# A change to a kernel

A Trainium2 kernel in Tile. Each change is traced through the code before it is run; then its result is given, and at the end why.

## The inputs

From the reference program:

~~~python
kernel_name = 'mk_seq_postln_d2_jaxref_r4_4921a9'
~~~

The reference program's inputs, by name, type and shape:

~~~text
L0_attn_x: float32 [8, 512, 256]
L0_attn_conv_w: float32 [3, 256, 4]
L0_attn_conv_b: float32 [3, 256]
L0_attn_wr_w: float32 [3, 256, 256]
L0_attn_wr_b: float32 [3, 256]
L0_attn_wi_w: float32 [3, 256, 256]
L0_attn_wi_b: float32 [3, 256]
L0_attn_log_a: float32 [3, 256]
L0_attn_wo_w: float32 [3, 256, 256]
L0_attn_norm_w: float32 [3, 256]
L0_attn_norm_out_w: float32 [256]
L0_ffn_Wg: float32 [256, 8]
L0_ffn_W1: float32 [8, 256, 512]
L0_ffn_W2: float32 [8, 512, 256]
L1_attn_Wq: float32 [256, 256]
L1_attn_Wk: float32 [256, 256]
L1_attn_Wv: float32 [256, 256]
L1_attn_rel_table: float32 [511, 16]
L1_attn_gamma: float32 [256]
L1_attn_beta: float32 [256]
L1_ffn_router_w: float32 [256, 16]
L1_ffn_router_b: float32 [16]
L1_ffn_w1: float32 [16, 256, 512]
L1_ffn_b1: float32 [16, 512]
L1_ffn_w2: float32 [16, 512, 256]
L1_ffn_b2: float32 [16, 256]
~~~

## The kernel

This version passes the check below.

~~~python
import math
from contextlib import ExitStack
import numpy as np
import concourse.bass as bass
import concourse.tile as tile
from concourse import mybir
from concourse.masks import make_identity
F32 = mybir.dt.float32
I32 = mybir.dt.int32
AF = mybir.ActivationFunctionType
ALU = mybir.AluOpType
AX = mybir.AxisListType
PSUM = bass.MemoryType.PSUM
P = 128
B, S, D = 8, 512, 256
T = B * S
NC = T // P
DC = D // P
NL, KCONV = 3, 4
F = 512
FC = F // P
E0, E1, TOPK = 8, 16, 4
CAP = T // E0
H, HD, HP = 16, 16, 32
LN_EPS, RMS_EPS, ATT_EPS = 1e-5, 1e-6, 1e-3
LOG_LO, CUM_LO = math.log(1e-7), -80.0
CB, WRB, WIB, LA, NRM, NPAR = 4, 5, 6, 7, 8, 9
RW = D + E1 + 4
LT = T + P
NT0 = (T + E0 * (P - 1)) // P
NT1 = (T * TOPK + E1 * (P - 1)) // P
NW = 4
WPK = DC * F + FC * D + FC + E1
def layernorm(nc, pool, dst, src, n, eps, name):
    st = pool.tile([P, n, 6], F32, tag=f"ln_st{n}", name=f"st_{name}")
    mv = pool.tile([P, n, 2], F32, tag=f"ln_mv{n}", name=f"mv_{name}")
    rs = pool.tile([P, n], F32, tag=f"ln_rs{n}", name=f"rs_{name}")
    for c in range(n):
        nc.vector.bn_stats(st[:, c, :], src[:, c, :])
    for c in range(n):
        nc.vector.bn_aggr(mv[:, c, :], st[:, c, :])
    nc.scalar.activation(rs, mv[:, :, 1], AF.Sqrt, bias=eps)
    nc.vector.reciprocal(rs, rs)
    for c in range(n):
        nc.vector.tensor_scalar(
            dst[:, c, :], src[:, c, :], mv[:, c, 0:1], rs[:, c : c + 1],
            ALU.subtract, ALU.mult,
        )
def transpose_tokens(nc, psum, tag, ident, xT, x_tok, group):
    for dc in range(DC):
        ps = psum.tile([P, 4 * P], F32, tag=tag, name=f"tp_{group}_{dc}")
        for j in range(4):
            nc.tensor.transpose(
                ps[:, j * P : (j + 1) * P],
                x_tok[:, group * 4 + j, dc * P : (dc + 1) * P],
                ident,
            )
        dst = xT[:, dc, group * 4 * P : (group + 1) * 4 * P]
        if dc == 0:
            nc.vector.tensor_copy(dst, ps)
        else:
            nc.scalar.copy(dst, ps)
def recurrent_layers(tc, x_tok, xT, ident, eps6, eps5, a):
    nc = tc.nc
    NB = 2
    W = NB * S
    NCH = W // P
    with ExitStack() as ctx:
        wp = ctx.enter_context(tc.tile_pool(name="rw", bufs=1))
        big = ctx.enter_context(tc.tile_pool(name="rbig", bufs=2))
        sm = ctx.enter_context(tc.tile_pool(name="rsm", bufs=2))
        psA = ctx.enter_context(tc.tile_pool(name="rpsA", bufs=2, space=PSUM))
        psB = ctx.enter_context(tc.tile_pool(name="rpsB", bufs=2, space=PSUM))
        psT = ctx.enter_context(tc.tile_pool(name="rpsT", bufs=2, space=PSUM))
        par = wp.tile([P, NL, DC, NPAR], F32, name="par")
        nc.sync.dma_start(par, a["par"])
        for q in range(T // W):
            nc.sync.dma_start(
                xT[:, :, q * W : (q + 1) * W],
                a["xT"][:, q * W : (q + 1) * W].rearrange("(dc p) t -> p dc t", p=P),
            )
        w = {}
        for n in ("wr", "wi", "wo"):
            w[n] = wp.tile([P, NL, DC, D], F32, name=n)
            for l in range(NL):
                nc.scalar.dma_start(
                    w[n][:, l], a[n][l].rearrange("(dc p) o -> p dc o", p=P)
                )
        nwb = wp.tile([P, D], F32, name="nwb")
        nc.scalar.dma_start(nwb, a["nw_last"].partition_broadcast(P))
        nob = wp.tile([P, D], F32, name="nob")
        nc.scalar.dma_start(nob, a["nw_out"].partition_broadcast(P))
        for q in range(T // W):
            nc.sync.dma_start(
                x_tok[:, q * NCH : (q + 1) * NCH, :],
                a["x"][q * W : (q + 1) * W, :].rearrange("(c p) d -> p c d", p=P),
            )
        ones = wp.tile([P, 1], F32, name="ones")
        nc.vector.memset(ones, 1.0)
        hb = wp.tile([P, NL, DC, 2], F32, name="hb")
        nc.vector.tensor_scalar_mul(hb, par[:, :, :, WRB : WIB + 1], 0.5)
        la = par[:, :, :, LA]
        sp = wp.tile([P, NL, DC], F32, name="sp")
        lin = wp.tile([P, NL, DC], F32, name="lin")
        nc.vector.tensor_scalar(sp, la, -1.0, 20.0, ALU.mult, ALU.min)
        nc.vector.tensor_scalar(lin, la, -1.0, -20.0, ALU.mult, ALU.add)
        nc.vector.tensor_scalar_max(lin, lin, 0.0)
        nc.scalar.activation(sp, sp, AF.Exp)
        nc.scalar.activation(sp, sp, AF.Ln, bias=ones)
        nc.vector.tensor_add(sp, sp, lin)
        nc.vector.tensor_scalar_max(sp, sp, 1e-30)
        neg4 = wp.tile([P, NL, DC], F32, name="neg4")
        pos4 = wp.tile([P, NL, DC], F32, name="pos4")
        neg8 = wp.tile([P, NL, DC], F32, name="neg8")
        mlim = wp.tile([P, NL, DC], F32, name="mlim")
        clim = wp.tile([P, NL, DC], F32, name="clim")
        nc.vector.tensor_scalar_mul(neg4, sp, -4.0)
        nc.vector.tensor_scalar_mul(pos4, sp, 4.0)
        nc.vector.tensor_scalar_mul(neg8, sp, -8.0)
        nc.vector.reciprocal(mlim, neg4)
        nc.vector.tensor_scalar_mul(clim, mlim, CUM_LO)
        nc.vector.tensor_scalar_mul(mlim, mlim, LOG_LO)
        for l in range(NL):
            for q in range(T // W):
                tg = f"{l}_{q}"
                xc = big.tile([P, DC, W], F32, tag="xc", name=f"xc_{tg}")
                for dc in range(DC):
                    src = xT[:, dc, q * W : (q + 1) * W].rearrange("p (b t) -> p b t", b=NB)
                    dst = xc[:, dc, :].rearrange("p (b t) -> p b t", b=NB)
                    nc.vector.tensor_scalar(
                        dst, src, par[:, l, dc, 3:4], par[:, l, dc, CB : CB + 1],
                        ALU.mult, ALU.add,
                    )
                    for s in range(1, KCONV):
                        nc.vector.scalar_tensor_tensor(
                            dst[:, :, s:], src[:, :, : S - s], par[:, l, dc, 3 - s : 4 - s],
                            dst[:, :, s:], ALU.mult, ALU.add,
                        )
                R = big.tile([P, DC, W], F32, tag="R", name=f"R_{tg}")
                I = big.tile([P, DC, W], F32, tag="I", name=f"I_{tg}")
                for g, (wn, dst) in enumerate((("wr", R), ("wi", I))):
                    for oc in range(DC):
                        ps = psA.tile([P, W], F32, tag="gate", name=f"gate_{tg}_{g}_{oc}")
                        for n in range(W // 512):
                            for dc in range(DC):
                                nc.tensor.matmul(
                                    ps[:, n * 512 : (n + 1) * 512],
                                    w[wn][:, l, dc, oc * P : (oc + 1) * P],
                                    xc[:, dc, n * 512 : (n + 1) * 512],
                                    start=(dc == 0),
                                    stop=(dc == DC - 1),
                                )
                        nc.scalar.activation(
                            dst[:, oc, :], ps, AF.Tanh, bias=hb[:, l, oc, g : g + 1], scale=0.5
                        )
                Q = big.tile([P, DC, W], F32, tag="Q", name=f"Q_{tg}")
                C = big.tile([P, DC, W], F32, tag="C", name=f"C_{tg}")
                En = big.tile([P, DC, W], F32, tag="E", name=f"E_{tg}")
                for dc in range(DC):
                    nc.vector.tensor_scalar(
                        R[:, dc, :], R[:, dc, :], 1.0, mlim[:, l, dc : dc + 1], ALU.add, ALU.min
                    )
                    nc.scalar.activation(
                        Q[:, dc, :], R[:, dc, :], AF.Exp, scale=neg8[:, l, dc : dc + 1]
                    )
                    for b in range(NB):
                        at = slice(b * S, (b + 1) * S)
                        nc.vector.tensor_tensor_scan(
                            C[:, dc, at], R[:, dc, at],
                            clim[:, l, dc : dc + 1].to_broadcast([P, S]),
                            0.0, ALU.add, ALU.min,
                        )
                    nc.scalar.activation(
                        En[:, dc, :], C[:, dc, :], AF.Exp, scale=pos4[:, l, dc : dc + 1]
                    )
                    nc.scalar.activation(
                        C[:, dc, :], C[:, dc, :], AF.Exp, scale=neg4[:, l, dc : dc + 1]
                    )
                nc.vector.tensor_scalar(Q, Q, 1.0, -1e-6, ALU.subtract, ALU.min)
                nc.scalar.activation(Q, Q, AF.Sqrt, scale=-1.0)
                nc.gpsimd.tensor_mul(Q, Q, En)
                nc.vector.scalar_tensor_tensor(I, I, 1.0, xc, ALU.add, ALU.mult)
                nc.vector.scalar_tensor_tensor(I, I, 0.5, Q, ALU.mult, ALU.mult)
                for dc in range(DC):
                    for b in range(NB):
                        at = slice(b * S, (b + 1) * S)
                        nc.vector.tensor_tensor_scan(
                            En[:, dc, at], ones.to_broadcast([P, S]), I[:, dc, at],
                            0.0, ALU.mult, ALU.add,
                        )
                nc.gpsimd.tensor_mul(En, En, C)
                Y = big.tile([P, NCH, D], F32, tag="Y", name=f"Y_{tg}")
                ss = sm.tile([P, NCH], F32, tag="ss", name=f"ss_{tg}")
                for c in range(0, NCH, 2):
                    ps = psB.tile([P, 2, D], F32, tag="wo", name=f"wo_{tg}_{c}")
                    for j in range(2):
                        for dc in range(DC):
                            nc.tensor.matmul(
                                ps[:, j, :],
                                En[:, dc, (c + j) * P : (c + j + 1) * P],
                                w["wo"][:, l, dc, :],
                                start=(dc == 0),
                                stop=(dc == DC - 1),
                            )
                    nc.vector.tensor_copy(Y[:, c : c + 2, :], ps)
                    for j in range(2):
                        junk = sm.tile([P, D], F32, tag="junk", name=f"junk_{tg}_{c}_{j}")
                        nc.scalar.activation(
                            junk, Y[:, c + j, :], AF.Square, accum_out=ss[:, c + j : c + j + 1]
                        )
                nc.scalar.activation(ss, ss, AF.Sqrt, bias=eps6, scale=1.0 / D)
                nc.vector.reciprocal(ss, ss)
                if l < NL - 1:
                    for c in range(NCH):
                        nc.vector.tensor_scalar_mul(Y[:, c, :], Y[:, c, :], ss[:, c : c + 1])
                    for dc in range(DC):
                        for g in range(NCH // 4):
                            ps = psT.tile([P, 512], F32, tag="tp", name=f"tp_{tg}_{dc}_{g}")
                            for j in range(4):
                                nc.tensor.transpose(
                                    ps[:, j * P : (j + 1) * P],
                                    Y[:, 4 * g + j, dc * P : (dc + 1) * P],
                                    ident,
                                )
                            nc.scalar.mul(
                                xT[:, dc, q * W + g * 512 : q * W + (g + 1) * 512],
                                ps, par[:, l, dc, NRM : NRM + 1],
                            )
                    continue
                ss2 = sm.tile([P, NCH], F32, tag="ss2", name=f"ss2_{tg}")
                for c in range(NCH):
                    nc.vector.scalar_tensor_tensor(
                        Y[:, c, :], Y[:, c, :], ss[:, c : c + 1], nwb, ALU.mult, ALU.mult
                    )
                    junk = sm.tile([P, D], F32, tag="junk", name=f"junk2_{tg}_{c}")
                    nc.scalar.activation(
                        junk, Y[:, c, :], AF.Square, accum_out=ss2[:, c : c + 1]
                    )
                nc.scalar.activation(ss2, ss2, AF.Sqrt, bias=eps6, scale=1.0 / D)
                nc.vector.reciprocal(ss2, ss2)
                for c in range(NCH):
                    nc.vector.scalar_tensor_tensor(
                        Y[:, c, :], Y[:, c, :], ss2[:, c : c + 1], nob, ALU.mult, ALU.mult
                    )
                xs = x_tok[:, q * NCH : (q + 1) * NCH, :]
                nc.gpsimd.tensor_add(xs, xs, Y)
                layernorm(nc, sm, xs, xs, NCH, eps5, tg)
class Lists:
    def __init__(self, tc, ctx, name, E, NT, x_ext, a):
        nc = tc.nc
        self.tc, self.nc, self.name, self.E, self.NT = tc, nc, name, E, NT
        rp = self.rp = ctx.enter_context(tc.tile_pool(name=f"{name}r", bufs=1))
        self.hp = ctx.enter_context(tc.tile_pool(name=f"{name}h", bufs=3))
        self.sm = ctx.enter_context(tc.tile_pool(name=f"{name}s", bufs=2))
        self.psX = ctx.enter_context(tc.tile_pool(name=f"{name}psX", bufs=2, space=PSUM))
        self.psH = ctx.enter_context(tc.tile_pool(name=f"{name}psH", bufs=4, space=PSUM))
        self.psO = ctx.enter_context(tc.tile_pool(name=f"{name}psO", bufs=2, space=PSUM))
        self.dram = ctx.enter_context(
            tc.tile_pool(name=f"{name}d", bufs=1, space=bass.MemoryType.DRAM)
        )
        self.rows = self.dram.tile([E * LT + P, RW], F32, name=f"{name}rows")
        self.written = []
        self.tri = rp.tile([P, P], F32, name=f"{name}tri")
        nc.sync.dma_start(self.tri, a["c_tri"])
        self.iot = rp.tile([P, E], F32, name=f"{name}iot")
        nc.sync.dma_start(self.iot, a["c_iota"][:E].partition_broadcast(P))
        self.pno = rp.tile([P, 1], F32, name=f"{name}pno")
        nc.sync.dma_start(self.pno, a["c_part"])
        self.off = rp.tile([P, E], F32, name=f"{name}off")
        nc.vector.tensor_scalar_mul(self.off, self.iot, float(LT))
        self.ones = rp.tile([P, P], F32, name=f"{name}ones")
        nc.vector.memset(self.ones, 1.0)
        nc.gpsimd.memset(x_ext[:, :, D:], 0.0)
        ids = x_ext[:, :, D + E1 : D + E1 + 1].bitcast(I32)
        nc.gpsimd.iota(ids, pattern=[[1, NC], [0, 1]], base=0, channel_multiplier=NC)
        none = self.none = rp.tile([P, RW], F32, name=f"{name}none")
        nc.gpsimd.memset(none, 0.0)
        nc.gpsimd.iota(
            none[:, D + E1 : D + E1 + 1].bitcast(I32), pattern=[[0, 1]], base=T, channel_multiplier=1
        )
        nc.sync.dma_start(self.rows[E * LT :, :], none)
    def put(self, place, row):
        tc = self.tc
        ins = self.nc.gpsimd.indirect_dma_start(
            out=self.rows[:, :], out_offset=bass.IndirectOffsetOnAxis(ap=place, axis=0),
            in_=row, in_offset=None, bounds_check=self.E * LT - 1, oob_is_err=False,
        ).ins
        tc.declare_no_dep(ins, group=self.name, reason="rows of their own")
        tc.add_to_no_dep_group(self.name, ins)
        self.written.append(ins)
    def close(self, n):
        tc, nc, rp, E, NT, nm = self.tc, self.nc, self.rp, self.E, self.NT, self.name
        NH = -(-NT // P)
        end = rp.tile([P, E], I32, name=f"{nm}end")
        nc.vector.scalar_tensor_tensor(end, n, self.pno, self.off, ALU.add, ALU.add)
        for e in range(E):
            self.put(end[:, e : e + 1], self.none)
        full = rp.tile([P, 1], F32, name=f"{nm}full")
        fence = nc.gpsimd.memset(full, 0.0).ins
        for ins in self.written:
            tc.add_manual_dep(
                fence, ins.name,
                mybir.DependencyInfo(mybir.DependencyClass.Sync, mybir.DependencyReason.DATA),
                reason="the lists are full",
            )
        tc.declare_fence(fence, group=nm)
        nb_i = rp.tile([P, E], I32, name=f"{nm}nb_i")
        nc.vector.tensor_scalar_add(nb_i, n, float(P - 1))
        nc.vector.tensor_single_scalar(nb_i, nb_i, 7, ALU.logical_shift_right)
        nb = rp.tile([P, E], F32, name=f"{nm}nb")
        nc.vector.tensor_copy(nb, nb_i)
        cum = rp.tile([P, E], F32, name=f"{nm}cum")
        nc.vector.tensor_tensor_scan(cum, self.ones[:, :E], nb, 0.0, ALU.mult, ALU.add)
        tab = self.tab = rp.tile([P, NH, 4], I32, name=f"{nm}tab")
        for h in range(NH):
            tno = rp.tile([P, 2], F32, name=f"{nm}tno{h}")
            nc.vector.tensor_scalar_add(tno[:, 0:1], self.pno, float(h * P))
            nc.vector.tensor_scalar_add(tno[:, 1:2], self.pno, float(h * P - NW))
            le = rp.tile([P, E], F32, name=f"{nm}le{h}")
            le2 = rp.tile([P, E], F32, name=f"{nm}le2{h}")
            et = rp.tile([P, 2], F32, name=f"{nm}et{h}")
            blk = rp.tile([P, 1], F32, name=f"{nm}blk{h}")
            nc.vector.tensor_scalar(
                le2, cum, tno[:, 1:2], None, ALU.is_le, ALU.add, accum_out=et[:, 1:2]
            )
            nc.vector.tensor_scalar(
                le, cum, tno[:, 0:1], None, ALU.is_le, ALU.add, accum_out=et[:, 0:1]
            )
            nc.vector.scalar_tensor_tensor(
                le2, le, 1.0, nb, ALU.mult, ALU.mult, accum_out=blk
            )
            nc.vector.tensor_sub(blk, tno[:, 0:1], blk)
            nc.vector.tensor_scalar_mul(blk, blk, float(P))
            nc.vector.scalar_tensor_tensor(blk, et[:, 0:1], float(LT), blk, ALU.mult, ALU.add)
            nc.vector.tensor_scalar_min(tab[:, h, 0:1], blk, float(E * LT))
            nc.vector.tensor_scalar(
                tab[:, h, 1:2], et[:, 0:1], float(P), float(E * P - P), ALU.mult, ALU.min
            )
            nc.vector.tensor_tensor(tab[:, h, 2:3], et[:, 0:1], et[:, 1:2], ALU.not_equal)
    def run(self, ident, w_pack, bias, done):
        nc, rp, hp, E, NT, nm = self.nc, self.rp, self.hp, self.E, self.NT, self.name
        psX, psH, psO = self.psX, self.psH, self.psO
        ws = [rp.tile([P, WPK], F32, name=f"{nm}ws{i}") for i in range(NW)]
        xgs, hTs = {}, {}
        def load(t):
            def value(n, hi):
                return nc.values_load_multi_w_load_instructions(
                    self.tab[t % P : t % P + 1, t // P, n : n + 1],
                    engines=[mybir.EngineType.SP], min_val=0, max_val=hi,
                    skip_runtime_bounds_check_because="clamped where the table is made",
                )[1][0]
            base, wrow = value(0, E * LT), value(1, E * P - P)
            xg = hp.tile([P, RW], F32, tag="xg", bufs=NW + 1, name=f"{nm}xg_{t}")
            nc.sync.dma_start(xg, self.rows[bass.ds(base, P), :])
            w = w_pack.rearrange("e p f -> (e p) f")[bass.ds(wrow, P), :]
            if t < NW:
                nc.sync.dma_start(ws[t % NW], w)
            else:
                nc.sync.dma_start(ws[t % NW], w, cond=value(2, 1))
            xgs[t] = xg
        def turn(t):
            xg = xgs[t]
            ps = psX.tile([P, DC, P], F32, tag="x", name=f"{nm}xp_{t}")
            for dc in range(DC):
                nc.tensor.transpose(ps[:, dc, :], xg[:, dc * P : (dc + 1) * P], ident)
            xq = hp.tile([P, DC, P], F32, tag="xq", name=f"{nm}xq_{t}")
            nc.vector.tensor_copy(xq, ps)
            xgs[t] = (xg, xq)
        def first(t):
            xg, xq = xgs[t]
            w = ws[t % NW]
            hT = hp.tile([P, FC, P], F32, tag="hT", name=f"{nm}hT_{t}")
            for fc in range(FC):
                ps = psH.tile([P, P], F32, tag="h", name=f"{nm}h_{t}_{fc}")
                for dc in range(DC):
                    o = dc * F + fc * P
                    nc.tensor.matmul(
                        ps, w[:, o : o + P], xq[:, dc, :],
                        start=(dc == 0), stop=(dc == DC - 1),
                    )
                o = DC * F + FC * D + fc
                if bias:
                    nc.scalar.activation(hT[:, fc, :], ps, AF.Gelu, bias=w[:, o : o + 1])
                else:
                    nc.scalar.activation(hT[:, fc, :], ps, AF.Gelu)
            hTs[t] = hT
        def second(t):
            xg, _ = xgs.pop(t)
            hT = hTs.pop(t)
            w = ws[t % NW]
            ps = psO.tile([P, D], F32, tag="o", name=f"{nm}o_{t}")
            for fc in range(FC):
                o = DC * F + fc * D
                nc.tensor.matmul(
                    ps, hT[:, fc, :], w[:, o : o + D], start=(fc == 0), stop=(fc == FC - 1)
                )
            done(t, xg, ps, w)
        for t in range(NW):
            load(t)
        turn(0)
        for t in range(NT + 1):
            if t < NT:
                first(t)
            if t + 1 < NT:
                turn(t + 1)
            if t > 0:
                second(t - 1)
                if t + NW - 1 < NT:
                    load(t + NW - 1)
def expert_choice_gates(nc, rp, psR, ident, x_tok_T, a, M, W):
    NS = NC // 2
    wg = rp.tile([P, DC, E0], F32, name="wg")
    nc.sync.dma_start(wg, a["Wg"].rearrange("(dc p) e -> p dc e", p=P))
    blk = rp.tile([P, P], F32, name="blk")
    nc.sync.dma_start(blk, a["c_blk"])
    low = rp.tile([P, P], F32, name="low")
    nc.sync.dma_start(low, a["c_low"])
    lg = psR.tile([P, NC, E0], F32, tag="x", name="lg0")
    for c in range(NC):
        for dc in range(DC):
            nc.tensor.matmul(
                lg[:, c, :], x_tok_T[:, dc, c * P : (c + 1) * P], wg[:, dc, :],
                start=(dc == 0), stop=(dc == DC - 1),
            )
    ex = rp.tile([P, NC, E0], F32, name="ex0")
    st = rp.tile([P, NC], F32, name="st0")
    nc.vector.reduce_max(st, lg, AX.X)
    nc.vector.tensor_sub(ex, lg, st.unsqueeze(2).to_broadcast([P, NC, E0]))
    nc.scalar.activation(ex, ex, AF.Exp)
    nc.vector.reduce_sum(st, ex, AX.X)
    nc.vector.reciprocal(st, st)
    pr = rp.tile([P, 2, E0, NS], F32, name="pr0")
    for jh in range(2):
        nc.vector.tensor_mul(
            pr[:, jh].rearrange("p e s -> p s e"),
            ex.rearrange("p (s j) e -> p j s e", j=2)[:, jh],
            st.rearrange("p (s j) -> p j s", j=2)[:, jh].unsqueeze(2).to_broadcast([P, NS, E0]),
        )
    pt_ps = psR.tile([P, 2 * P], F32, tag="x", name="pt_ps")
    for jh in range(2):
        nc.tensor.transpose(
            pt_ps[:, jh * P : (jh + 1) * P], pr[:, jh].rearrange("p e s -> p (e s)"), ident
        )
    pt = rp.tile([P, 2 * P], F32, name="pt")
    nc.vector.tensor_copy(pt, pt_ps)
    thr = rp.tile([P, 1], I32, name="thr")
    nc.vector.memset(thr, 0)
    for bit in range(29, -1, -1):
        cand = rp.tile([P, 1], I32, tag="cand", bufs=2, name=f"cand{bit}")
        nc.vector.tensor_single_scalar(cand, thr, 1 << bit, ALU.bitwise_or)
        hit = rp.tile([P, 2 * P], F32, tag="hit", bufs=2, name=f"hit{bit}")
        cnt = rp.tile([P, 1], F32, tag="cnt", bufs=2, name=f"cnt{bit}")
        nc.vector.tensor_scalar(
            hit, pt, cand.bitcast(F32), None, ALU.is_ge, ALU.add, accum_out=cnt
        )
        tot = psR.tile([P, 1], F32, tag="x", name=f"tot{bit}")
        nc.tensor.matmul(tot, blk, cnt, start=True, stop=True)
        ge = rp.tile([P, 1], I32, tag="ge", bufs=2, name=f"ge{bit}")
        nc.vector.tensor_single_scalar(ge, tot, float(CAP), ALU.is_ge)
        nc.vector.scalar_tensor_tensor(
            thr, ge, bit, thr, ALU.logical_shift_left, ALU.bitwise_or
        )
    thr_f = thr.bitcast(F32)
    sel = rp.tile([P, 2 * P], F32, name="sel")
    eq = rp.tile([P, 2 * P], F32, name="eq")
    rank = rp.tile([P, 2 * P], F32, name="rank")
    ngt = rp.tile([P, 1], F32, name="ngt")
    left = rp.tile([P, 1], F32, name="left")
    one = rp.tile([P, 1], F32, name="one")
    nc.vector.memset(one, 1.0)
    nc.vector.tensor_scalar(sel, pt, thr_f, None, ALU.is_gt, ALU.add, accum_out=ngt)
    nc.vector.tensor_scalar(eq, pt, thr_f, None, ALU.is_equal)
    nc.vector.tensor_tensor_scan(
        rank, one.to_broadcast([P, 2 * P]), eq, 0.0, ALU.mult, ALU.add
    )
    before = psR.tile([P, 1], F32, tag="x", name="before")
    nc.tensor.matmul(before, blk, ngt, start=True, stop=False)
    nc.tensor.matmul(before, low, rank[:, 2 * P - 1 : 2 * P], start=False, stop=True)
    nc.vector.tensor_scalar(left, before, -1.0, float(CAP), ALU.mult, ALU.add)
    nc.vector.scalar_tensor_tensor(eq, rank, left, eq, ALU.is_le, ALU.mult)
    nc.vector.tensor_add(sel, sel, eq)
    sl_ps = psR.tile([P, 2 * P], F32, tag="x", name="sl_ps")
    for jh in range(2):
        nc.tensor.transpose(
            sl_ps[:, jh * P : (jh + 1) * P], sel[:, jh * P : (jh + 1) * P], ident
        )
    sl = rp.tile([P, 2, E0, NS], F32, name="sl")
    nc.vector.tensor_copy(sl.rearrange("p j e s -> p (j e s)"), sl_ps)
    desc = rp.tile([P, E0, NS], F32, name="desc")
    for e in range(E0):
        nc.vector.memset(desc[:, e, :], float(E0 - e))
    for jh in range(2):
        Sj, Pj = sl[:, jh], pr[:, jh]
        def across(op, src, dst):
            nc.vector.tensor_reduce(dst, src.rearrange("p e s -> p s e"), AX.X, op)
        def spread(v):
            return v.unsqueeze(1).to_broadcast([P, E0, NS])
        top = rp.tile([P, NS], F32, tag="top", bufs=2, name=f"top{jh}")
        wgt = W[:, jh]
        across(ALU.max, Sj, top)
        nc.vector.tensor_sub(Sj, spread(top), Sj)
        nc.vector.scalar_tensor_tensor(Pj, Sj, -4.0, Pj, ALU.mult, ALU.add)
        across(ALU.max, Pj, wgt)
        nc.vector.tensor_tensor(Sj, Pj, spread(wgt), ALU.is_equal)
        nc.vector.tensor_mul(Sj, Sj, desc)
        across(ALU.max, Sj, top)
        nc.vector.tensor_tensor(
            M.rearrange("p (s j) e -> p j e s", j=2)[:, jh], Sj, spread(top), ALU.is_equal
        )
def expert_choice_layer(tc, x_ext, xT, ident, a):
    nc = tc.nc
    x_tok = x_ext[:, :, :D]
    with ExitStack() as ctx:
        L = Lists(tc, ctx, "m0", E0, NT0, x_ext, a)
        rp = L.rp
        res = L.dram.tile([T + P, D], F32, name="res0")
        for g in range(NC // 4):
            transpose_tokens(nc, L.psH, "h", ident, xT, x_tok, g)
        M = rp.tile([P, NC, E0], F32, name="M0")
        expert_choice_gates(
            nc, rp, L.psX, ident, xT, a, M, x_ext[:, :, D].rearrange("p (s j) -> p j s", j=2)
        )
        rk = L.psX.tile([P, NC, E0], F32, tag="x", name="rk0")
        nc.tensor.matmul(rk, L.tri, M, start=True, stop=True)
        tot = L.psX.tile([P, NC, E0], F32, tag="x", name="tot0")
        nc.tensor.matmul(tot, L.ones, M, start=True, stop=True)
        keep = rp.tile([P, E0, NC], F32, name="keep0")
        nc.vector.memset(keep, 1.0)
        nc.vector.memset(keep[:, :, 0:1], 0.0)
        cnt = rp.tile([P, E0, NC], F32, name="cnt0")
        nc.vector.tensor_copy(cnt, tot.rearrange("p c e -> p e c"))
        upto = rp.tile([P, E0, NC], F32, name="upto0")
        nc.vector.tensor_tensor_scan(
            upto.rearrange("p e c -> p (e c)"), keep.rearrange("p e c -> p (e c)"),
            cnt.rearrange("p e c -> p (e c)"), 0.0, ALU.mult, ALU.add,
        )
        n = rp.tile([P, E0], F32, name="n0")
        nc.vector.tensor_copy(n, upto[:, :, NC - 1])
        nc.vector.tensor_sub(cnt, upto, cnt)
        nc.vector.tensor_add(cnt, cnt, L.off.unsqueeze(2).to_broadcast([P, E0, NC]))
        pl = rp.tile([P, NC, E0], F32, name="pl0")
        nc.vector.tensor_add(pl, rk, cnt.rearrange("p e c -> p c e"))
        nc.vector.tensor_mul(pl, pl, M)
        slot = rp.tile([P, NC], I32, name="slot0")
        fs = rp.tile([P, NC], F32, name="fs0")
        nc.vector.reduce_sum(fs, pl, AX.X)
        nc.vector.tensor_copy(slot, fs)
        for c in range(NC):
            L.put(slot[:, c : c + 1], x_ext[:, c, :])
        L.close(n)
        moved = []
        def done(t, row, ps, w):
            z = L.hp.tile([P, D], F32, tag="z", bufs=4, name=f"z_{t}")
            nc.vector.scalar_tensor_tensor(
                z, ps, row[:, D : D + 1], row[:, :D], ALU.mult, ALU.add
            )
            ins = nc.gpsimd.indirect_dma_start(
                out=res[:, :],
                out_offset=bass.IndirectOffsetOnAxis(
                    ap=row[:, D + E1 : D + E1 + 1].bitcast(I32), axis=0
                ),
                in_=z, in_offset=None, bounds_check=T + P - 1, oob_is_err=False,
            )
        L.run(ident, a["w0_pack"], False, done)
        src = res[:T, :].rearrange("(p c) d -> p c d", p=P)
        for g in range(NC // 4):
            nc.sync.dma_start(x_tok[:, g * 4 : (g + 1) * 4, :], src[:, g * 4 : (g + 1) * 4, :])
def attention_layer(tc, x_tok, xT, ident, eps5, eps3, a):
    nc = tc.nc
    NQ = S // P
    VW = HD + 1
    with ExitStack() as ctx:
        wp = ctx.enter_context(tc.tile_pool(name="aw", bufs=1))
        qk = ctx.enter_context(tc.tile_pool(name="aqk", bufs=2))
        pp = ctx.enter_context(tc.tile_pool(name="ap", bufs=10))
        sm = ctx.enter_context(tc.tile_pool(name="as", bufs=2))
        wq = wp.tile([P, DC, H * HP], F32, name="wq")
        nc.sync.dma_start(wq, a["Wq"].rearrange("(dc p) o -> p dc o", p=P))
        wk = wp.tile([P, DC, H * HP], F32, name="wk")
        nc.sync.dma_start(wk, a["Wk"].rearrange("(dc p) o -> p dc o", p=P))
        wv = wp.tile([P, DC, D], F32, name="wv")
        nc.sync.dma_start(wv, a["Wv"].rearrange("(dc p) o -> p dc o", p=P))
        bt = wp.tile([P, 8, P], F32, name="bt")
        nc.sync.dma_start(bt, a["bt"].rearrange("p (i y) -> p i y", i=8))
        gam = wp.tile([P, D], F32, name="gam")
        nc.sync.dma_start(gam, a["gamma"].partition_broadcast(P))
        bet = wp.tile([P, D], F32, name="bet")
        nc.sync.dma_start(bet, a["beta"].partition_broadcast(P))
        krow = wp.tile([P, 1], F32, name="krow")
        nc.sync.dma_start(krow, a["c_krow"])
        V = wp.tile([P, NC, H, VW], F32, name="V")
        AO = wp.tile([P, NC, D], F32, name="AO")
        nc.gpsimd.memset(V[:, :, :, HD : HD + 1], 1.0)
        with ExitStack() as pre:
            psT = pre.enter_context(tc.tile_pool(name="apsT", bufs=3, space=PSUM))
            psV = pre.enter_context(tc.tile_pool(name="apsV", bufs=3, space=PSUM))
            for g in range(NC // 4):
                xs = x_tok[:, g * 4 : (g + 1) * 4, :]
                layernorm(nc, sm, xs, xs, 4, eps5, f"m0_{g}")
                transpose_tokens(nc, psT, "t", ident, xT, x_tok, g)
                for c in range(4 * g, 4 * g + 4, 2):
                    ps = psV.tile([P, 2, D], F32, tag="o", name=f"v_{c}")
                    for j in range(2):
                        for dc in range(DC):
                            nc.tensor.matmul(
                                ps[:, j, :], xT[:, dc, (c + j) * P : (c + j + 1) * P], wv[:, dc, :],
                                start=(dc == 0), stop=(dc == DC - 1),
                            )
                    nc.vector.tensor_copy(
                        V[:, c : c + 2, :, :HD], ps.rearrange("p c (h d) -> p c h d", h=H)
                    )
            for h in range(H):
                bh = sm.tile([P, 7, 8, HD], F32, tag="bh", name=f"bh_{h}")
                y0 = 4 * (15 - h)
                for wdw in range(7):
                    nc.gpsimd.tensor_copy(bh[:, wdw], bt[:, :, y0 + wdw : y0 + wdw + 61 : 4])
                bhf = bh.rearrange("p w i j -> p w (i j)")
                ps = psV.tile([P, NQ, B, HD], F32, tag="o", name=f"bv_{h}")
                for qc in range(NQ):
                    for kc in range(NQ):
                        nc.tensor.matmul(
                            ps[:, qc],
                            bhf[:, 3 + kc - qc, :],
                            V.rearrange("p (b k) h o -> p k b h o", b=B)[:, kc, :, h, :HD],
                            start=(kc == 0),
                            stop=(kc == NQ - 1),
                        )
                for qc in range(NQ):
                    nc.scalar.copy(
                        AO.rearrange("p (b q) o -> p q b o", b=B)[:, qc, :, h * HD : (h + 1) * HD],
                        ps[:, qc],
                    )
        psA = ctx.enter_context(tc.tile_pool(name="apsA", bufs=3, space=PSUM))
        psB = ctx.enter_context(tc.tile_pool(name="apsB", bufs=3, space=PSUM))
        psO = ctx.enter_context(tc.tile_pool(name="apsO", bufs=1, space=PSUM))
        psM = ctx.enter_context(tc.tile_pool(name="apsM", bufs=1, space=PSUM))
        po = psO.tile([P, S], F32, name="po")
        nc.vector.memset(po, 0.0)
        nmx = [wp.tile([P, NQ, 4, HP], F32, name=f"nmx{i}") for i in range(2)]
        for t in nmx:
            nc.gpsimd.memset(t, 0.0)
        units = [(b, g) for b in range(B) for g in range(H // 4)]
        qTs, kTs, qAs, pes = {}, {}, {}, {}
        def proj(u, n):
            b, g = units[u]
            wt = (wq, wk)[n]
            ps = psM.tile([P, S], F32, tag="m", name=f"qk_{u}_{n}")
            for dc in range(DC):
                nc.tensor.matmul(
                    ps, wt[:, dc, g * P : (g + 1) * P], xT[:, dc, b * S : (b + 1) * S],
                    start=(dc == 0), stop=(dc == DC - 1),
                )
            if n == 0:
                qTs[u] = qk.tile([P, S], F32, tag="qT", name=f"qT_{u}")
                nc.scalar.mul(qTs[u], ps, D ** -0.5)
            else:
                kTs[u] = qk.tile([P, S], F32, tag="kT", bufs=3, name=f"kT_{u}")
                nc.scalar.activation(kTs[u], ps, AF.Identity, bias=krow)
        def scores(u, i):
            qc, pair = i // 2, i % 2
            for h4 in (2 * pair, 2 * pair + 1):
                r = slice(h4 * HP, (h4 + 1) * HP)
                ps = psA.tile([P, S], F32, tag="s", name=f"s_{u}_{i}_{h4}")
                nc.tensor.matmul(
                    ps, qTs[u][r, qc * P : (qc + 1) * P], kTs[u][r, :], start=True, stop=True
                )
                nc.vector.tensor_reduce(
                    nmx[u % 2][:, qc, h4, HD : HD + 1], ps, AX.X, ALU.max, negate=True
                )
        def maxima(u):
            ps = psM.tile([P, S], F32, tag="m", name=f"mx_{u}")
            for qc in range(NQ):
                nc.tensor.transpose(
                    ps[:, qc * P : (qc + 1) * P],
                    nmx[u % 2][:, qc].rearrange("p h r -> p (h r)"), ident,
                )
            qAs[u] = qk.tile([P, S], F32, tag="qA", name=f"qA_{u}")
            nc.vector.tensor_add(qAs[u], qTs[u], ps)
        def expo(u, i):
            kc, pair = i // 2, 1 - i % 2
            for h4 in (2 * pair, 2 * pair + 1):
                r = slice(h4 * HP, (h4 + 1) * HP)
                ps = psB.tile([P, S], F32, tag="t", name=f"t_{u}_{i}_{h4}")
                nc.tensor.matmul(
                    ps, kTs[u][r, kc * P : (kc + 1) * P], qAs[u][r, :], start=True, stop=True
                )
                pes[u, kc, h4] = pp.tile([P, S], F32, tag="pe", name=f"pe_{u}_{kc}_{h4}")
                nc.scalar.activation(pes[u, kc, h4], ps, AF.Exp)
        def weigh(u, kc):
            b, g = units[u]
            for h4 in range(4):
                nc.tensor.matmul(
                    po[h4 * HP : h4 * HP + VW, :], V[:, b * NQ + kc, 4 * g + h4, :],
                    pes.pop((u, kc, h4)), start=(kc == 0), stop=(kc == NQ - 1),
                )
        def finish(u):
            b, g = units[u]
            oT = qk.tile([P, S], F32, tag="oT", name=f"oT_{u}")
            nc.scalar.copy(oT, po)
            ps = psM.tile([P, NQ, 4, HP], F32, tag="m", name=f"ot_{u}")
            for qc in range(NQ):
                nc.tensor.transpose(
                    ps[:, qc].rearrange("p h r -> p (h r)"), oT[:, qc * P : (qc + 1) * P], ident
                )
            den = sm.tile([P, NQ * 4], F32, tag="den", name=f"den_{u}")
            psf = ps.rearrange("p q h r -> p (q h) r")
            nc.vector.reciprocal(den, psf[:, :, HD])
            on = sm.tile([P, NQ, 4, HD], F32, tag="on", name=f"on_{u}")
            nc.vector.tensor_mul(
                on.rearrange("p q h d -> p (q h) d"), psf[:, :, :HD],
                den.unsqueeze(2).to_broadcast([P, NQ * 4, HD]),
            )
            dst = AO[:, b * NQ : (b + 1) * NQ, g * 4 * HD : (g + 1) * 4 * HD]
            nc.gpsimd.tensor_add(dst, dst, on.rearrange("p q h d -> p q (h d)"))
        U = len(units)
        proj(0, 0)
        proj(0, 1)
        for t in range(8 * U + 24):
            u, i = divmod(t, 8)
            if 0 <= u < U:
                scores(u, i)
            v, j = divmod(t - 10, 8)
            if 0 <= v < U:
                expo(v, j)
            v, j = divmod(t - 12, 8)
            if 0 <= v < U and j % 2 == 0:
                weigh(v, j // 2)
            if i == 0 and 0 <= u - 1 < U:
                maxima(u - 1)
            if i in (5, 6) and u + 1 < U:
                proj(u + 1, i - 5)
            v, j = divmod(t - 12 - 7, 8)
            if 0 <= v < U and j == 0:
                finish(v)
        for g in range(NC // 8):
            ao = AO[:, g * 8 : (g + 1) * 8, :]
            xs = x_tok[:, g * 8 : (g + 1) * 8, :]
            layernorm(nc, sm, ao, ao, 8, eps3, f"ao_{g}")
            nc.vector.tensor_mul(ao, ao, gam.unsqueeze(1).to_broadcast([P, 8, D]))
            nc.gpsimd.tensor_add(xs, xs, bet.unsqueeze(1).to_broadcast([P, 8, D]))
            nc.vector.tensor_add(xs, xs, ao)
            layernorm(nc, sm, xs, xs, 8, eps5, f"ax_{g}")
def token_choice_layer(tc, x_ext, xT, ident, eps5, a, out):
    nc = tc.nc
    G = 8
    x_tok = x_ext[:, :, :D]
    with ExitStack() as ctx:
        L = Lists(tc, ctx, "m1", E1, NT1, x_ext, a)
        rp, hp, sm, psX, psH, psO, iot = L.rp, L.hp, L.sm, L.psX, L.psH, L.psO, L.iot
        gp = ctx.enter_context(tc.tile_pool(name="m1g", bufs=2))
        acc = [L.dram.tile([T + P, D], F32, name=f"acc{i}") for i in range(2)]
        wr = rp.tile([P, DC, E1], F32, name="wr1")
        nc.sync.dma_start(wr, a["router_w"].rearrange("(dc p) e -> p dc e", p=P))
        rb = rp.tile([P, E1], F32, name="rb1")
        nc.sync.dma_start(rb, a["router_b"].partition_broadcast(P))
        b2 = rp.tile([E1, D], F32, name="b2")
        nc.sync.dma_start(b2, a["b2"])
        zero = rp.tile([P, D], F32, name="zero1")
        nc.vector.memset(zero, 0.0)
        sums = [x[:T, :].rearrange("(p c) d -> p c d", p=P) for x in acc]
        nc.sync.dma_start(sums[1], zero.unsqueeze(1).to_broadcast([P, NC, D]))
        for x in acc:
            nc.sync.dma_start(x[T : T + P, :], zero)
        run = rp.tile([P, G + 1, E1], F32, name="run")
        nc.vector.memset(run[:, 0, :], 0.0)
        for g in range(NC // G):
            cs = slice(g * G, (g + 1) * G)
            for h in range(G // 4):
                transpose_tokens(nc, psH, "h", ident, xT, x_tok, g * G // 4 + h)
            lg = psX.tile([P, G, E1], F32, tag="x", name=f"lg1_{g}")
            for j in range(G):
                c = g * G + j
                for dc in range(DC):
                    nc.tensor.matmul(
                        lg[:, j, :], xT[:, dc, c * P : (c + 1) * P], wr[:, dc, :],
                        start=(dc == 0), stop=(dc == DC - 1),
                    )
            pr = gp.tile([P, G, E1], F32, tag="pr", name=f"pr1_{g}")
            st = gp.tile([P, G], F32, tag="st", name=f"st1_{g}")
            def spread(v):
                return v.unsqueeze(2).to_broadcast([P, G, E1])
            nc.vector.tensor_add(pr, lg, rb.unsqueeze(1).to_broadcast([P, G, E1]))
            nc.vector.reduce_max(st, pr, AX.X)
            nc.vector.tensor_sub(pr, pr, spread(st))
            nc.scalar.activation(pr, pr, AF.Exp)
            nc.vector.reduce_sum(st, pr, AX.X)
            nc.vector.reciprocal(st, st)
            nc.vector.tensor_mul(pr, pr, spread(st))
            m8 = gp.tile([P, G, 8], F32, tag="m8", name=f"m8_{g}")
            i8 = gp.tile([P, G, 8], mybir.dt.uint32, tag="i8", name=f"i8_{g}")
            for j in range(G):
                nc.vector.max(m8[:, j, :], pr[:, j, :])
                nc.vector.max_index(i8[:, j, :], m8[:, j, :], pr[:, j, :])
            fi = gp.tile([P, G, TOPK], F32, tag="fi", name=f"fi_{g}")
            nc.vector.tensor_copy(fi, i8[:, :, :TOPK])
            hot = gp.tile([P, G * TOPK, E1], F32, tag="hot", name=f"hot_{g}")
            nc.vector.tensor_tensor(
                hot, iot.unsqueeze(1).to_broadcast([P, G * TOPK, E1]),
                fi.rearrange("p g k -> p (g k)").unsqueeze(2).to_broadcast([P, G * TOPK, E1]),
                ALU.is_equal,
            )
            M = gp.tile([P, G, E1], F32, tag="M", name=f"M_{g}")
            nc.vector.tensor_reduce(
                M, hot.rearrange("p (g k) e -> p g e k", k=TOPK), AX.X, ALU.add
            )
            C = x_ext[:, cs, D : D + E1]
            nc.vector.tensor_mul(pr, pr, M)
            nc.vector.reduce_sum(st, m8[:, :, :TOPK], AX.X)
            nc.vector.reciprocal(st, st)
            nc.vector.tensor_mul(C, pr, spread(st))
            for j in range(G):
                nc.vector.tensor_add(run[:, j + 1, :], run[:, j, :], M[:, j, :])
            rk = psX.tile([P, G, E1], F32, tag="x", name=f"rk_{g}")
            nc.tensor.matmul(rk, L.tri, M, start=True, stop=False)
            nc.tensor.matmul(rk, L.ones, run[:, :G, :], start=False, stop=True)
            nc.vector.tensor_add(pr, rk, L.off.unsqueeze(1).to_broadcast([P, G, E1]))
            nc.vector.tensor_copy(run[:, 0, :], run[:, G, :])
            nc.vector.tensor_mul(
                hot.rearrange("p (g k) e -> p g k e", k=TOPK),
                hot.rearrange("p (g k) e -> p g k e", k=TOPK),
                pr.unsqueeze(2).to_broadcast([P, G, TOPK, E1]),
            )
            nc.vector.reduce_sum(fi.rearrange("p g k -> p (g k)"), hot, AX.X)
            slot = rp.tile([P, G, TOPK], I32, name=f"slot_{g}")
            nc.vector.tensor_copy(slot, fi)
            for j in range(G):
                for k in range(TOPK):
                    L.put(slot[:, j, k : k + 1], x_ext[:, g * G + j, :])
            for h in range(G // 4):
                ps = psX.tile([E1, 4 * P], F32, tag="x", name=f"ct_ps{g}_{h}")
                for j in range(4):
                    nc.tensor.transpose(ps[:, j * P : (j + 1) * P], C[:, 4 * h + j, :], ident)
                ct = gp.tile([E1, 4 * P], F32, tag="ct", name=f"ct_{g}_{h}")
                nc.vector.tensor_copy(ct, ps)
                xb = gp.tile([P, 4, D], F32, tag="xb", name=f"xb_{g}_{h}")
                for c2 in range(2):
                    po = psO.tile([P, 2, D], F32, tag="o", name=f"b2_{g}_{h}_{c2}")
                    for j in range(2):
                        r = (2 * c2 + j) * P
                        nc.tensor.matmul(po[:, j, :], ct[:, r : r + P], b2, start=True, stop=True)
                    c = g * G + 4 * h + 2 * c2
                    nc.vector.tensor_add(xb[:, 2 * c2 : 2 * c2 + 2, :], x_tok[:, c : c + 2, :], po)
                c = g * G + 4 * h
                nc.sync.dma_start(sums[0][:, c : c + 4, :], xb)
        nps = psX.tile([P, E1], F32, tag="x", name="n_ps")
        nc.tensor.matmul(nps, L.ones, run[:, 0, :], start=True, stop=True)
        n = rp.tile([P, E1], F32, name="n1")
        nc.vector.tensor_copy(n, nps)
        L.close(n)
        def done(t, row, ps, w):
            gt = sm.tile([P, 1], F32, tag="gt", bufs=4, name=f"gt_{t}")
            junk = sm.tile([P, E1], F32, tag="junk", name=f"junk_{t}")
            nc.vector.scalar_tensor_tensor(
                junk, row[:, D : D + E1], 1.0, w[:, WPK - E1 :], ALU.mult, ALU.mult, accum_out=gt
            )
            y = hp.tile([P, D], F32, tag="y", bufs=4, name=f"y_{t}")
            nc.vector.tensor_scalar_mul(y, ps, gt)
            nc.gpsimd.indirect_dma_start(
                out=acc[t % 2][:, :],
                out_offset=bass.IndirectOffsetOnAxis(
                    ap=row[:, D + E1 : D + E1 + 1].bitcast(I32), axis=0
                ),
                in_=y, in_offset=None, compute_op=ALU.add,
            )
        L.run(ident, a["w_pack"], True, done)
        for g in range(NC // 4):
            ys = []
            for i in range(2):
                yt = hp.tile([P, 4, D], F32, tag=f"f{i}", name=f"f{i}_{g}")
                nc.sync.dma_start(yt, sums[i][:, g * 4 : (g + 1) * 4, :])
                ys.append(yt)
            nc.gpsimd.tensor_add(ys[0], ys[0], ys[1])
            layernorm(nc, sm, ys[0], ys[0], 4, eps5, f"m1_{g}")
            nc.sync.dma_start(
                out[g * 4 * P : (g + 1) * 4 * P, :].rearrange("(c p) d -> p c d", p=P), ys[0]
            )
def block(tc, a, out, stages=4):
    nc = tc.nc
    with tc.tile_pool(name="const", bufs=1) as cp:
        ident = cp.tile([P, P], F32, name="ident")
        make_identity(nc, ident)
        eps = {}
        for n, v in (("eps5", LN_EPS), ("eps6", RMS_EPS), ("eps3", ATT_EPS)):
            eps[n] = cp.tile([P, 1], F32, name=n)
            nc.vector.memset(eps[n], v)
        x_ext = cp.tile([P, NC, RW], F32, name="x_ext")
        x_tok = x_ext[:, :, :D]
        xT = cp.tile([P, DC, T], F32, name="xT")
        recurrent_layers(tc, x_tok, xT, ident, eps["eps6"], eps["eps5"], a)
        if stages > 1:
            expert_choice_layer(tc, x_ext, xT, ident, a)
        if stages > 2:
            attention_layer(tc, x_tok, xT, ident, eps["eps5"], eps["eps3"], a)
        if stages > 3:
            token_choice_layer(tc, x_ext, xT, ident, eps["eps5"], a, out)
        else:
            nc.sync.dma_start(out.rearrange("(c p) d -> p c d", p=P), x_tok)
def pack(w1, w2, b1):
    e = w1.shape[0]
    hot = np.repeat(np.eye(e, E1, dtype=w1.dtype)[:, None, :], P, axis=1)
    return np.ascontiguousarray(np.concatenate([
        w1.reshape(e, DC, P, F).transpose(0, 2, 1, 3).reshape(e, P, DC * F),
        w2.reshape(e, FC, P, D).transpose(0, 2, 1, 3).reshape(e, P, FC * D),
        b1.reshape(e, FC, P).transpose(0, 2, 1), hot,
    ], axis=2))
def layouts(i):
    con = np.ascontiguousarray
    i = {k: np.asarray(v) for k, v in i.items()}
    m = {}
    x = i["L0_attn_x"].reshape(T, D)
    m["x"], m["xT"] = con(x), con(x.T)
    chan = lambda v: v.reshape(NL, DC, P, -1).transpose(2, 0, 1, 3)
    m["par"] = con(np.concatenate(
        [chan(i["L0_attn_" + n]) for n in ("conv_w", "conv_b", "wr_b", "wi_b", "log_a", "norm_w")],
        axis=3,
    ))
    for n in ("wr", "wi", "wo"):
        m[n] = con(i[f"L0_attn_{n}_w"].transpose(0, 2, 1))
    m["nw_last"], m["nw_out"] = con(i["L0_attn_norm_w"][NL - 1]), i["L0_attn_norm_out_w"]
    m["Wg"] = i["L0_ffn_Wg"]
    for n in ("Wq", "Wk"):
        w = np.zeros((D, H, HP), i["L1_attn_" + n].dtype)
        w[:, :, :HD] = i["L1_attn_" + n].reshape(D, H, HD)
        m[n] = w.reshape(D, H * HP)
    m["Wv"], m["gamma"], m["beta"] = i["L1_attn_Wv"], i["L1_attn_gamma"], i["L1_attn_beta"]
    tab = i["L1_attn_rel_table"]
    row = 8 * np.arange(P)[None, None, :] + 7 + np.arange(8)[:, None, None] - np.arange(8)[None, :, None]
    m["bt"] = con(tab[np.minimum(row, tab.shape[0] - 1)].transpose(0, 3, 1, 2).reshape(P, 8 * P))
    m["router_w"], m["router_b"] = i["L1_ffn_router_w"], i["L1_ffn_router_b"]
    m["w0_pack"] = pack(i["L0_ffn_W1"], i["L0_ffn_W2"], np.zeros((E0, F), np.float32))
    m["w_pack"] = pack(i["L1_ffn_w1"], i["L1_ffn_w2"], i["L1_ffn_b1"])
    m["b2"] = i["L1_ffn_b2"]
    p = np.arange(P)
    same = (p[:, None] // 16) == (p[None, :] // 16)
    m["c_tri"] = (p[:, None] < p[None, :]).astype(np.float32)
    m["c_iota"] = np.arange(E1, dtype=np.float32)
    m["c_part"] = p.astype(np.float32).reshape(P, 1)
    m["c_krow"] = (p % HP == HD).astype(np.float32).reshape(P, 1)
    m["c_blk"] = same.astype(np.float32)
    m["c_low"] = (same & (p[:, None] < p[None, :])).astype(np.float32)
    return m
def kernel(**inputs):
    import concourse.bacc as bacc
    from concourse.bass_utils import run_bass_kernel_spmd
    nc = bacc.Bacc("TRN2", target_bir_lowering=False, num_devices=1)
    arrays, aps = {}, {}
    for name, v in layouts(inputs).items():
        arrays[f"in_{name}"] = np.ascontiguousarray(v)
        aps[name] = nc.dram_tensor(
            f"in_{name}", v.shape, mybir.dt.from_np(v.dtype), kind="ExternalInput"
        ).ap()
    out = nc.dram_tensor("out", (T, D), F32, kind="ExternalOutput").ap()
    with tile.TileContext(nc) as tc:
        block(tc, aps, out)
    r = run_bass_kernel_spmd(nc, [arrays], core_ids=[0])
    return r.results[0]["out"].reshape(B, S, D)
~~~

## The check

Each version is built for the chip and then run in the instruction-level simulator with its race detector on. The run must end, and the outputs must be finite and agree with the reference within bounds. A version can fail by a data race, a semaphore race, a deadlock, NaN or inf, wrong values, a read of memory that it has not written, or a refusal by the build. The simulator fills memory that was never written with NaN and refuses most reads of bytes that still belong to an earlier tile. Tile gives a tile its slot at its first write; tiles of one tag take their slots in the order in which the code first writes them, while other ready work may be reordered; a deadlock over slots is found when the kernel is built. The race detector takes semaphore waits and drains, with what follows from them, as order. Queue order serves between TensorE's matmuls and transposes, except in the row-tile case below; on another engine it does not order a compute instruction's write after an earlier compute instruction's read, whatever the distance. It also counts as data races, when nothing orders them, two engines on one PSUM bank and 32-partition quadrant, reads included; two matmuls from different row tiles of one tiling mode into one bank and quadrant; and two Pool instructions in which different Q7 cores both read or both write the same 16 partitions, the cores being counted from each operand's start partition. A wait on an engine's compute instruction covers its earlier compute instructions. Most reads of SBUF or PSUM bytes last written under another tensor's name are refused, padding included.

## Change 1, to the kernel above

~~~diff
--- before.py
+++ after.py
@@ -25,6 +25,7 @@
 LN_EPS, RMS_EPS, ATT_EPS = 1e-5, 1e-6, 1e-3
 LOG_LO, CUM_LO = math.log(1e-7), -80.0
 CB, WRB, WIB, LA, NRM, NPAR = 4, 5, 6, 7, 8, 9
+SYNC = mybir.DependencyInfo(mybir.DependencyClass.Sync, mybir.DependencyReason.DATA)
 RW = D + E1 + 4
 LT = T + P
 NT0 = (T + E0 * (P - 1)) // P
@@ -298,11 +299,7 @@
         full = rp.tile([P, 1], F32, name=f"{nm}full")
         fence = nc.gpsimd.memset(full, 0.0).ins
         for ins in self.written:
-            tc.add_manual_dep(
-                fence, ins.name,
-                mybir.DependencyInfo(mybir.DependencyClass.Sync, mybir.DependencyReason.DATA),
-                reason="the lists are full",
-            )
+            tc.add_manual_dep(fence, ins.name, SYNC, reason="the lists are full")
         tc.declare_fence(fence, group=nm)
         nb_i = rp.tile([P, E], I32, name=f"{nm}nb_i")
         nc.vector.tensor_scalar_add(nb_i, n, float(P - 1))
@@ -560,11 +557,20 @@
                     ap=row[:, D + E1 : D + E1 + 1].bitcast(I32), axis=0
                 ),
                 in_=z, in_offset=None, bounds_check=T + P - 1, oob_is_err=False,
-            )
+            ).ins
+            if len(moved) > 0:
+                tc.declare_no_dep(ins, moved[-1], reason="rows of their own")
+            if len(moved) > 1:
+                tc.add_manual_dep(ins, moved[-2].name, SYNC, reason="two under way")
+            moved.append(ins)
         L.run(ident, a["w0_pack"], False, done)
         src = res[:T, :].rearrange("(p c) d -> p c d", p=P)
         for g in range(NC // 4):
-            nc.sync.dma_start(x_tok[:, g * 4 : (g + 1) * 4, :], src[:, g * 4 : (g + 1) * 4, :])
+            ins = nc.sync.dma_start(
+                x_tok[:, g * 4 : (g + 1) * 4, :], src[:, g * 4 : (g + 1) * 4, :]
+            ).ins
+            for last in moved[-2:]:
+                tc.add_manual_dep(ins, last.name, SYNC, reason="all rows are there")
 def attention_layer(tc, x_tok, xT, ident, eps5, eps3, a):
     nc = tc.nc
     NQ = S // P
~~~

### Trace

1. The diff, in its order.
 - A module constant `SYNC` is added, a `DependencyInfo` of class Sync and reason DATA. It touches no memory.
 - In `Lists.close`, the `add_manual_dep` call from the fence to each instruction of `self.written` now passes `SYNC`.
 - In `expert_choice_layer.done`, the scatter into the DRAM tile `res` now keeps its `.ins`, is declared independent of `moved[-1]`, and gets a manual dependency on `moved[-2]`.
 - The eight reads of `res[:T]` into `x_tok` each get manual dependencies on the last two scatters.
 - No pool tag, PSUM bank, shape or index changes.

2. `SYNC` in `close`. The same class and reason objects are passed, now as one shared object that no printed line changes. `mybir` is imported above the constant. The fence still depends on every put by name. This closes at once.

3. Names. `moved = []` was already defined before `done`, and `done` only appends to it, so no rebinding occurs. `.ins` is taken from an indirect DMA exactly as `put` takes it. `declare_no_dep` is used in `put` with `group=`. Here its second positional argument is an instruction; the signature is not printed, so the verdict does not rest on it.

4. The chain by hand.
 - t=0: `moved` is empty, no edge.
 - t=1: no dependency on 0, and no manual edge because the length is 1.
 - t=2: released from 1, waits for 0.
 - t=20: released from 19, waits for 18.
 - NT0 = (4096 + 8*127)//128 = 5112//128 = 39, so the last trip is t=38: released from 37, waits for 36.
 The edges form an even chain 0, 2, ..., 38 and an odd chain 1, 3, ..., 37. Two neighbours may be in flight together, as the reason text "two under way" says.

5. Do the final reads see all rows? `moved[-2:]` holds 37 and 38. A wait on 38 covers the even chain, because 38 was issued only after 36 had completed, and so down to 0; a wait on 37 covers the odd chain. Every scatter is therefore complete before `src` is read. This closes by the two chains together.

6. Is a `z` or `xg` slot reused too early? `z` has bufs=4, and `z_t` takes the slot of `z_{t-4}`; the scatter still reads `z` and the id column of `row` under ordinary tracking, and the declaration names only the pair of scatters. `xg` has NW+1 = 5 slots under the same tracking. The slot releases still wait for the scatters as accessors. This closes.

7. Are the rows of two neighbouring scatters really disjoint? The index is `row[:, D + E1 : D + E1 + 1]`, the id carried in the gathered row. For real tokens, ids come from `nc.gpsimd.iota(ids, pattern=[[1, NC], [0, 1]], base=0, channel_multiplier=NC)`: distinct values 0..4095. `M` marks one expert per token, since `desc` breaks ties, so a token sits in one list only. For real rows the claim "rows of their own" holds.

8. Padding rows. `none` gets ids from `base=T, channel_multiplier=1`, that is 4096..4223. `close` puts all 128 rows of `none` at positions n..n+127 of every list, and `__init__` writes `none` again at `self.rows[E * LT :, :]`. So every expert's padding carries ids from the same 128 values. Are these writes dropped? The scatter has `bounds_check=T + P - 1` = 4223, so ids up to 4223 are legal, and `res` is `[T + P, D]`. They land.

9. Which neighbours share them? The table sets column 0 to min(et*LT + 128*blk, E*LT). For t past the number of blocks in use, et = 8, so base = E*LT and the tile is all 128 `none` rows. Blocks in use are the sum of ceil(n_e/128) with the n_e adding to 4096, so between 32 and 39. With ordinary remainders, eight lists waste about 8*64 = 512 rows, giving about 36 blocks. Then t = 36, 37 and 38 are all pure padding, each writing `res` rows 4096..4223. With 38 blocks, t=37 is normally the partial tail of the last list and writes 4096 upward, while t=38 writes all 128, so they still meet. Only 39 used blocks, requiring waste of 896 out of at most 1016 rows, would avoid the collision at the tail.

10. Does anything else order 37 and 38? Both are issued from GpSimd. The Trainium skill, on DMA engines, states that two DMAs through the same engine are not ordered and nothing orders DMAs across the 16 engines; only the completion semaphore serves. The wait of 38 is on 36, not 37. The vector op writing `z_38` needs the slot of `z_34`, the PSUM result and `row`; none waits for scatter 37. No load follows after t = 38 was loaded: `load(t + NW - 1)` stops at 38, issued during t=35. So the write of 37 and the write of 38 to rows 4096..4223 have no order.

11. Values. The padding rows have zero gate and zero x, so z is 0 in both, and rows T and up are never read by `src = res[:T, :]`. The numbers in the output stay right; the harm lies only in the two unordered writes to the same DRAM bytes.

12. Weighing. No space, no operand rule and no cycle is affected: all new edges point from a later instruction to an earlier one. The reads of the final rows are covered. What remains is the overlap on the spare rows at the tail, present for nearly any split of tokens over the experts, on any schedule. The lists' own puts are unordered too, but they have distinct destinations, so they do not show this overlap. The forecast is a data race between two neighbouring padding scatters into `res`.

Verdict before the run: it fails with a data race (chance of passing: 8 in 100).

### Result

The version failed with a data race.

~~~text
RaceCondition: Single-core race (core 0)
WRITE(res0_1946) without proper synchronization with prior op WRITE(res0_1946) that updates DMASW3_49 to 160, but this WRITE only waited on DMASW3_49 >= 144. Both are SDMA packets (numbered per (queue, engine) ring, over the whole run, in the order their producers registered them): prior is packet #75 on SWDGE queue 0 (qPoolDynamic) engine 4; current is packet #76 on SWDGE queue 0 (qPoolDynamic) engine 0: different SDMA engines of one queue, and nothing but a waited semaphore orders packets across engines. Remedy: wait the earlier DMA's semaphore before issuing the later one, or keep every pac [cut]
Prior Instruction I-4288 :  PL DMACopy wait:S[DVE_49]>=830 out=[dt.float32@res0_1946_set:[[256, 4224], [1, 256]]] in=[dt.float32@z_35_4284_set:[[256, 128], [1, 256]], dt.int32@m0xg_35_4119_set+272:[[276, 128], [1, 1]], R[Pool_val_4223_4286]] queue=qPoolDynamic mode=Copy oob_is_err=False cce_op=AluOpType.bypass single_packet=False ant_dge_precooked=False  update:S[DMASW3_49]+=16
Current Instruction I-4320 :  PL DMACopy wait:S[DVE_49]>=832 out=[dt.float32@res0_1946_set:[[256, 4224], [1, 256]]] in=[dt.float32@z_36_4316_set:[[256, 128], [1, 256]], dt.int32@m0xg_36_4163_set+272:[[276, 128], [1, 1]], R[Pool_val_4223_4318]] queue=qPoolDynamic mode=Copy oob_is_err=False cce_op=AluOpType.bypass single_packet=False ant_dge_precooked=False  update:S[DMASW4_49]+=16
~~~

## Trying a fix

Steps 8 to 10 found this fault. The cut message names I-4288 and I-4320, the scatters of z_35 and z_36 into res0_1946, packets #75 on engine 4 and #76 on engine 0. The count 144 waited for falls short of 160. The repair must drop the padding ids, from T up, at the bound.

~~~diff
--- before.py
+++ after.py
@@ -557,5 +557,5 @@
                     ap=row[:, D + E1 : D + E1 + 1].bitcast(I32), axis=0
                 ),
-                in_=z, in_offset=None, bounds_check=T + P - 1, oob_is_err=False,
+                in_=z, in_offset=None, bounds_check=T - 1, oob_is_err=False,
             ).ins
             if len(moved) > 0:
~~~

Only ids 0 to 4095 now pass the bound, and each occurs once, so neighbouring scatters share no row and the declaration is true. Rows 4096 to 4223 of res stay unwritten, and src reads only res[:T]. The chain of two and the waits of the final reads stay. The new risk is a tile whose 128 ids are all dropped: it must still raise its semaphore fully, and dropped rows must not count as writes. No space or tile count changes. Chance of passing: 86 in 100.

The patched version passed the check.

The run confirms that the check accepts dropped padding ids; the patched version was not run on a chip. The patch cures the fault by removing the shared writes, keeps two scatters under way and adds no order. It gives up only the zeros in rows `T` and up, which nothing reads. "must drop the padding ids" is too strong: separate spare rows for neighbours, or a wait between them, would also do. No other printed place needs mending.

## Why change 1 failed

The rule is in the message and on the Trainium skill's DMA page: only a waited semaphore orders packets across engines. Before the change, ordinary tracking of `res` ordered these scatters.

On a chip (not run) the code shows no damage: padding has zero gate and zero x, so both scatters write zeros, and `src = res[:T, :]` never reads those rows. Only the checker objects.

The trace in hindsight. Steps 8 to 10 decided it. Step 9 is false in "Only 39 used blocks": with 38 blocks and a last list that is a multiple of 128, tile 37 holds no padding and of the two only tile 38 writes the spare rows. That needs 768 wasted rows from seven lists, which can give up to 889. Nor do 39 blocks always avoid the collision: 896 wasted rows leave padding in each of the eight lists, so if the last list has one block, tiles 37 and 38 are both partial tails and both write row 4096. Steps 9 and 10 followed 36 to 38; by step 9's own count of about 36 blocks, tail tile 35 already meets tile 36, the pair reported. Step 3 left the signature of `declare_no_dep` open; the version was built and run, which settles it. Step 11, on unchanged values, agrees with the code and with the patched version's pass.

To carry over. When a change declares neighbouring scatters independent because their rows are distinct, check the ids of padding rows too, and whether the bounds check drops them or lets them land on shared spare rows.
